# A change to a kernel

A Trainium2 kernel in raw Bass. Each change is traced through the code before it is run; then its result is given, and at the end why.

## The inputs

From the reference program:

~~~python
kernel_name = 'mk_macaron_d1_jaxref_r4_59a0f5'
~~~

The reference program's inputs, by name, type and shape:

~~~text
L0_attn_x: float32 [8, 1024, 256]
L0_attn_W: float32 [256, 256]
L0_attn_k_norm_w: float32 [16]
L0_attn_o_norm_w: float32 [256]
L0_attn_o_norm_b: float32 [256]
L0_attn_eta_raw: float32 [16]
L0_attn_lam_logit: float32 [16]
L0_ffn_wf: float32 [256, 256]
L0_ffn_uf: float32 [256, 256]
L0_ffn_bf: float32 [256]
L0_ffn_wi: float32 [256, 256]
L0_ffn_ui: float32 [256, 256]
L0_ffn_bi: float32 [256]
L0_ffn_wc: float32 [256, 256]
L0_ffn_uc: float32 [256, 256]
L0_ffn_bc: float32 [256]
L0_ffn_wo: float32 [256, 256]
L0_ffn_uo: float32 [256, 256]
L0_ffn_bo: float32 [256]
L0_ffn_in_c: float32 [256]
~~~

## The kernel

This version passes the check below. Parts that the changes do not touch are left out, as marked.

~~~python
from contextlib import ExitStack
import concourse.bass as bass
from concourse import mybir
F32 = mybir.dt.float32
I32 = mybir.dt.int32
ALU = mybir.AluOpType
ACT = mybir.ActivationFunctionType
AX = mybir.AxisListType
P = 128
B, L, D, H = 8, 1024, 256, 16
HD = D // H
KT = D // P
NB = L // P
C = 16
Q = 4
SETS = 4
LS = P // SETS
CHUNKS = L // 32
LN_EPS = 1e-5
RMS_EPS = 1.1920928955078125e-07
MAGIC = float(0x5F3759DF)
WF, WI, WC, WO, WS, UF, UI, UC, UO = range(9)
class Link:
    def __init__(self, eng, sem, base):
        self.eng, self.sem, self.at = eng, sem, base
    def __call__(self, ins):
        ins.then_inc(self.sem, 1)
        self.at = self.at + 1
        return self.at
    def wait(self):
        self.eng.wait_ge(self.sem, self.at)
    def wait_pos(self):
        wait_pos(self.eng, self.sem, self.at)
RSQRT_OPS = 11
LN_OPS = RSQRT_OPS + 1
def rsqrt(eng, link, y, x, a, src, eps, scale, ops):
    for k in ops:
        if k == 0:
            ins = eng.tensor_scalar(x, src, scale, eps, ALU.mult, ALU.add)
        elif k == 1:
            ins = eng.tensor_scalar(y.bitcast(I32), x.bitcast(I32), -0.5, MAGIC, ALU.mult, ALU.add)
        elif k % 3 == 2:
            ins = eng.tensor_tensor(a, y, y, ALU.mult)
        elif k % 3 == 0:
            ins = eng.scalar_tensor_tensor(out=a, in0=a, scalar=-0.5, in1=x, op0=ALU.mult, op1=ALU.mult)
        else:
            ins = eng.scalar_tensor_tensor(out=y, in0=a, scalar=1.5, in1=y, op0=ALU.add, op1=ALU.mult)
        link(ins)
        if k < ops[-1]:
            link.wait()
class LayerNorm:
    def __init__(self, stats, name, sem):
        self.x, self.a, self.rs, self.nm = (stats[:, k, :] for k in range(4))
        self.found, self.applied = sem(f"{name}_found"), sem(f"{name}_applied")
        self.bn_done = sem(f"{name}_bn_done")
    def stats_bn(self, dve, n, src, stats):
        link = Link(dve, self.bn_done, 16 * n)
        for b in range(8):
            link(dve.bn_stats(stats[:, b, 0:6], src[:, b, :]))
    def coefficients_bn(self, dve, n, stats):
        link = Link(dve, self.bn_done, 16 * n + 8)
        link.wait()
        for b in range(8):
            link(dve.bn_aggr(stats[:, b, 6:8], stats[:, b, 0:6]))
        link.wait()
        wait_pos(dve, self.applied, 8 * n)
        link = Link(dve, self.found, n * LN_OPS)
        rsqrt(dve, link, self.rs, self.x, self.a, stats[:, :, 7], LN_EPS, 1.0, range(RSQRT_OPS))
        link.wait()
        link(dve.scalar_tensor_tensor(out=self.nm, in0=stats[:, :, 6], scalar=-1.0, in1=self.rs,
                                      op0=ALU.mult, op1=ALU.mult))
    def apply(self, act, n, dst, src, tiles):
        act.wait_ge(self.found, (n + 1) * LN_OPS)
        for b in tiles:
            act.activation(dst[:, b, :], src[:, b, :], ACT.Identity, bias=self.nm[:, b:b + 1],
                           scale=self.rs[:, b:b + 1]).then_inc(self.applied, 1)
class Block:
    def __init__(self, n):
        self.n, self.p = n, n % 2
        self.real = 0 <= n < NB
        self.reuses = n >= 2
        self.landed = 16 * (n // 2 + 1)
        self.quarters_landed = 4 * self.landed
    def ahead(self, d):
        return Block(self.n + d)
def wait_pos(eng, sem, value):
    if value > 0:
        eng.wait_ge(sem, value)
class Bank:
    def __init__(self, k, ps, sem):
        self.ps, self.full, self.read = ps, sem(f"bank{k}_full"), sem(f"bank{k}_read")
PERIOD = {0: ([(2, "g3")], [(1, "ln2")]),
          1: ([(3, "ta4"), (2, "gt0")], [(2, "gt1"), (3, "ta5"), (2, "inv1"), (1, "apply")]),
          2: ([(1, "lt0"), (3, "ta6")], [(1, "lt1"), (2, "al"), (1, "square"), (2, "inv2")]),
          3: ([(3, "ta7"), (1, "v01")], [(1, "v23"), (2, "inv3"), (1, "sums")]),
          4: ([(2, "tt0")], [(2, "tt1"), (1, "rms"), (1, "key")]),
          5: ([(2, "ta0")], [(1, "keys"), (2, "ta1"), (-1, "ln1")]),
          6: ([(1, "kt0"), (2, "ta2")], [(1, "kt1"), (1, "km0"), (-1, "lc1")]),
          7: ([(1, "g0"), (-1, "ap0")], [(1, "g1"), (1, "km1"), (-1, "ap1")])}
LAST_GRAM, LAST_UNIT = [(1, "g2")], [(2, "ta3")]
GRAMS = ("g0", "g1", "g2", "g3")
UNITS = tuple(f"ta{m}" for m in range(8))
HOPS = 2 * CHUNKS
TILE = 8
SOLO = NB
JOIN = TILE * SOLO
FIRST_HOP = JOIN + 1
SECOND = JOIN + 2 * TILE
AT_POST = TILE
END = SECOND + TILE * NB + 3
def hop_at(i):
    s = i - FIRST_HOP
    return s if 0 <= s < HOPS else None
def pair_of(name):
    return (0, 1) if name.endswith("0") else (2, 3)
def fill_table():
    table, counts, turn, behind_hop, ahead_of_hop = {}, [0] * 8, {}, {}, {}
    last_hop = None
    def put(bank, *key):
        table[key] = (bank, counts[bank])
        counts[bank] += 1
        if bank >= 4:
            behind_hop[key] = last_hop
    def singles(banks, *keys):
        for key in keys:
            k = turn.get(banks, 0)
            put(banks[k % len(banks)], *key)
            turn[banks] = k + 1
    def pairs(banks, *keys):
        for key in keys:
            for par in range(2):
                put(banks[par], *key, par)
    def four(name, n, js=range(4)):
        return [(name, n, j) for j in js]
    def piece(name, n):
        if not 0 <= n < NB:
            return
        if name[:2] in ("gt", "tt", "lt", "kt"):
            singles((4, 5), *four(name[:2], n, pair_of(name)))
        elif name == "al":
            singles((4, 5), ("al", n))
        elif name in ("v01", "v23"):
            singles((4, 5), *four("v", n, (0, 1) if name == "v01" else (2, 3)))
        elif name in GRAMS:
            pairs((6, 7), ("g", n, int(name[1])))
        elif name in UNITS:
            m = int(name[2])
            put(6 + m % 2, "ta", n, m)
    singles((4, 5), *four("fr1", 0))
    for b in range(SOLO):
        for t in range(TILE):
            if t == 0 and b > 0:
                singles((4, 5), *four("fr1", b, (2, 3)))
            for behind, name in PERIOD[t][0]:
                piece(name, b - behind)
            if (b, t) == (0, 4):
                singles((4, 5), ("tab", 0))
            for behind, name in PERIOD[t][1]:
                piece(name, b - behind)
        for behind, name in LAST_GRAM:
            piece(name, b - behind)
        if b + 1 < NB:
            singles((4, 5), *four("fr1", b + 1, (0, 1)))
        for behind, name in LAST_UNIT:
            piece(name, b - behind)
        singles((4, 5), ("ct1", b))
    for i in range(JOIN, END):
# ... lines 168 to 171 left out
        if n < 0:
            for behind, name in PERIOD[t][0]:
                piece(name, b - behind)
        if hop_at(i) is not None:
            last_hop = hop_at(i)
            ahead_of_hop[last_hop] = list(counts)
        if n >= 0:
            for behind, name in PERIOD[t][0]:
                piece(name, b - behind)
        for behind, name in PERIOD[t][1]:
            piece(name, b - behind)
        if t == TILE - 1:
# ... lines 184 to 192 left out
def build(nc, x, weights, cols, rows, lanes, out):
    ctx = ExitStack()
    with ctx:
        def sb(name, shape):
            return ctx.enter_context(nc.sbuf_tensor(name, shape, F32))[:]
        def sem(name):
            return ctx.enter_context(nc.semaphore(name))
        x1_d = nc.dram_tensor("x1_scratch", (NB, P, B, D), F32).ap()
        xs_d = nc.dram_tensor("xs_scratch", (CHUNKS, P, LS * 32), F32).ap()
        kg_d = nc.dram_tensor("kg_scratch", (NB, P, 2 * P * HD), F32).ap()
        e_d = nc.dram_tensor("e_scratch", (2, P, P * HD), F32).ap()
        alpha_d = nc.dram_tensor("alpha_scratch", (NB, P, P), F32).ap()
# ... lines 205 to 226 left out
        alpha_l = sb("alpha_l", [P, P])
        rms = sb("rms", [P, P])
        BD = B * D
        io = sb("ffn_rows", [P, 4 * BD])
        def rows_of(k):
            return io[:, k * BD:(k + 1) * BD].rearrange("p (b d) -> p b d", b=B)
        def cols_of(v):
            return v.rearrange("p (k b c) -> p k b c", k=KT, b=B)
        xn, xt = rows_of(0), [rows_of(2), rows_of(3)]
        xn_flat = io[:, 0:BD]
        gates = [sb(f"gates{q}", [P, 3, D]) for q in range(2)]
# ... lines 238 to 250 left out
        key_rows = sb("key_rows", [P, BD])
# ... lines 252 to 259 left out
        psum = ctx.enter_context(nc.psum_tensor("ps", [P, 8 * 512], F32))[:]
        ps = [psum[:, 512 * k:512 * k + 512] for k in range(8)]
        bank = [Bank(k, ps[k], sem) for k in range(8)]
        FILL, BEHIND_HOP, AHEAD_OF_HOP = fill_table()
        z_done = sem("p2_z_done")
        def refill(pe, *key):
            k, o = FILL[key]
            wait_pos(pe, bank[k].read, o)
            if BEHIND_HOP.get(key) is not None:
                pe.wait_ge(z_done, SETS * min(BEHIND_HOP[key] + 1, HOPS - 1))
            return bank[k]
        def filled(eng, *key):
            k, o = FILL[key]
            eng.wait_ge(bank[k].full, o + 1)
            return bank[k]
        def emptied(eng, *key):
            k, o = FILL[key]
            eng.wait_ge(bank[k].read, o + 1)
        def by_turns(name):
            return [sem(f"{name}{p}") for p in range(2)]
        x_in = by_turns("p1_x_in")
        GATES = [(w, u, j * D + m * P, m) for w, u, j in ((WF, UF, 0), (WI, UI, 1)) for m in range(KT)]
        CAND = [(WC, UC, m * P, m) for m in range(KT)]
        XMM = [(0, w, col, m, k) for w, _, col, m in GATES for k in range(KT)] + \
              [(1, w, col, m, k) for w, _, col, m in CAND for k in range(KT)]
        CMM = [(0, u, col, m, k) for _, u, col, m in GATES for k in range(KT)] + \
              [(1, u, col, m, k) for _, u, col, m in CAND for k in range(KT)]
        NX, FI = len(XMM), len(GATES) * KT
        class Ffn:
            def __init__(self, tag, fr, ct, hs, solo, stats, xnT):
                self.fr, self.ct, self.hs = fr, ct, hs
                self.solo, self.xnT = solo, xnT
                self.ln = LayerNorm(stats, f"{tag}_ln", sem)
                self.fi_full, self.fi_read = sem(f"{tag}_fi_full"), sem(f"{tag}_fi_read")
                self.g_full, self.g_read = sem(f"{tag}_g_full"), sem(f"{tag}_g_read")
                self.products, self.c_done = sem(f"{tag}_fc_ig"), sem(f"{tag}_c_done")
                self.h_full = sem(f"{tag}_h_full")
                self.h_read, self.h_act, self.x_done = sem(f"{tag}_h_read"), sem(f"{tag}_h_act"), sem(f"{tag}_x_done")
            def fi_b(self, b):
                return [ps[0], ps[1]] if b.n < self.solo else [ps[0]]
            def g_b(self, b):
                return [ps[2], ps[3]] if b.n < self.solo else [ps[1]]
            def h_b(self, b):
                return [ps[0], ps[2], ps[1], ps[3]] if b.n < self.solo else [ps[0], ps[1], ps[0], ps[1]]
            def freed(self, b, t):
                return (3, 5)[t] if b.n < self.solo else 5
            def pe_front(self, pe, b, fills):
                for j in fills:
                    r, k = j // 2, j % 2
                    pe.wait_ge(self.ln.applied, 8 * b.n + 4 * r + 4)
                    dst = refill(pe, self.fr, b.n, j)
                    for e in range(4):
                        mm = pe.transpose(dst.ps[:, e * P:(e + 1) * P], xn[:, 4 * r + e, k * P:(k + 1) * P], ident)
                    mm.then_inc(dst.full, 1)
            def act_front(self, act, b, fills):
                for j in fills:
                    r, k = j // 2, j % 2
                    if j in (0, 2):
                        wait_pos(act, self.h_full, 4 * (b.n - len(self.xnT)) + 2 + j)
                    src = filled(act, self.fr, b.n, j)
                    act.copy(self.xnT[b.n % len(self.xnT)][:, k, 4 * r:4 * r + 4, :],
                             src.ps.rearrange("p (r c) -> p r c", r=4)).then_inc(src.read, 1)
            def act_apply(self, act, b, tiles):
                if b.n > 0:
                    filled(act, self.fr, b.n - 1, 3)
                self.ln.apply(act, b.n, xn, xt[b.p], tiles)
            def pe_step(self, pe, b, t, lo=0, hi=2 * NX):
                fi_b, g_b = self.fi_b(b), self.g_b(b)
# ... lines 328 to 330 left out
                for x in range(lo, hi):
# ... lines 332 to 334 left out
                    if x == 0:
# ... lines 336 to 338 left out
                        if t < turns:
                            wait_pos(pe, self.h_read, 5 * (b.n - 1) + self.freed(b, t))
                        else:
                            pe.wait_ge(self.fi_read, 8 * b.n + t - turns + 1)
                    if x == FI and t > 0:
                        wait_pos(pe, self.g_read, 8 * b.n + t - turns + 1)
                    if x == NX:
                        pe.wait_ge(self.c_done, 8 * b.n + t)
                    rhs = self.xnT[b.n % len(self.xnT)][:, k, t, :] if x < NX else cst[:, k * P:(k + 1) * P]
                    mm = pe.matmul(banks[g][:, col:col + P], wt[:, w, k, m * P:(m + 1) * P], rhs,
                                   start=(x in (0, FI)), stop=(k == KT - 1 and (t == 0 or x >= NX)),
                                   skip_group_check=True)
                    last = x + (NX if t == 0 else 0)
                    if last in (NX + FI - 1, 2 * NX - 1):
                        mm.then_inc(full[g], 1)
            def act_step(self, act, b, t, parts=(0, 1)):
                q = t % 2
                fi_b, g_b = self.fi_b(b), self.g_b(b)
                fi, gb = fi_b[t % len(fi_b)], g_b[t % len(g_b)]
                bias = bias0 if t == 0 else colv
                if 0 in parts:
                    act.wait_ge(self.fi_full, 8 * b.n + t + 1)
# ... lines 361 to 373 left out
            def dve_step(self, dve, b, t, parts=(0, 1)):
                q = t % 2
                if 0 in parts:
                    dve.wait_ge(self.fi_read, 8 * b.n + t + 1)
                    if t == 0:
                        for m in range(KT):
                            a = dve.tensor_scalar(fc[:, m * P:(m + 1) * P], gates[q][:, 0, m * P:(m + 1) * P],
                                                  colv[:, 3, m:m + 1], None, ALU.mult)
                    else:
                        dve.wait_ge(self.c_done, 8 * b.n + t)
                        a = dve.tensor_tensor(fc, gates[q][:, 0, :], cst, ALU.mult)
# ... lines 385 to 390 left out
            def pe_cterm(self, pe, b):
                pe.wait_ge(self.c_done, 8 * b.n + 8)
                dst = refill(pe, self.ct, b.n)
                for k in range(KT):
                    mm = pe.matmul(dst.ps[:, 0:D], cst[:, k * P:(k + 1) * P], wt[:, UO, k, :],
                                   start=(k == 0), stop=(k == KT - 1))
                mm.then_inc(dst.full, 1)
            def pe_h(self, pe, b, j):
                if j == 0:
                    pe.wait_ge(self.fi_read, 8 * b.n + 8)
                h_b = self.h_b(b)
                if h_b[j] is self.g_b(b)[-1]:
                    pe.wait_ge(self.g_read, 8 * b.n + 8)
                if j >= 2 and h_b[j] is h_b[j - 2]:
                    pe.wait_ge(self.h_read, 5 * b.n + j)
                for e in range(2):
                    for k in range(KT):
                        mm = pe.matmul(h_b[j][:, e * D:(e + 1) * D], self.xnT[b.n % len(self.xnT)][:, k, 2 * j + e, :], wt[:, WO, k, :],
                                       start=(e == 0 and k == 0), stop=(k == KT - 1), skip_group_check=True)
                mm.then_inc(self.h_full, 1)
            def dve_cterm(self, dve, b):
                src = filled(dve, self.ct, b.n)
                wait_pos(dve, self.h_read, 5 * b.n)
                dve.tensor_tensor(cterm, src.ps[:, 0:D], rowv[:, 0, :], ALU.add).then_inc(src.read, 1)
            def dve_h(self, dve, b, j):
                dve.wait_ge(self.h_full, 4 * b.n + j + 1)
                emptied(dve, self.ct, b.n)
                wait_pos(dve, self.x_done, 4 * b.n + j + 1 - len(self.hs))
                dve.tensor_tensor(self.hs[j % len(self.hs)], self.h_b(b)[j].rearrange("p (e d) -> p e d", e=2),
                                  cterm.unsqueeze(1).to_broadcast([P, 2, D]), ALU.add).then_inc(self.h_read, 2 if j == 0 else 1)
            def act_h(self, act, b, j):
                act.wait_ge(self.h_read, 5 * b.n + j + 2)
                h = self.hs[j % len(self.hs)]
                act.activation(h, h, ACT.Tanh).then_inc(self.h_act, 1)
            def dve_x(self, dve, b, j):
                dve.wait_ge(self.h_act, 4 * b.n + j + 1)
                v = xt[b.p][:, 2 * j:2 * j + 2, :]
                dve.scalar_tensor_tensor(out=v, in0=self.hs[j % len(self.hs)], scalar=0.5, in1=v,
                                         op0=ALU.mult, op1=ALU.add).then_inc(self.x_done, 1)
        ff = Ffn("f1", "fr1", "ct1", hs, SOLO, stats_buf[0], [cols_of(io[:, BD:2 * BD])])
        x_out = by_turns("p1_x_out")
        kg_out, xs_stored, alpha_out = sem("p1_kg_out"), sem("p1_xs_stored"), sem("p1_alpha_out")
        x1_in, o_out = by_turns("p2_x1_in"), by_turns("p2_out")
        ln2 = LayerNorm(stats_buf[1], "p1_ln2", sem)
        sq_done, ms_done, key_done, kg_done, halves, g_half, solved = (
            sem(f"p1_{k}") for k in ("sq_done", "ms_done", "key_done", "kg_done", "halves", "g_half", "solved"))
        KEY_OPS, KG_OPS = 2, 4
        MS_OPS = 1 + RSQRT_OPS
        SOLVE = 2 + 2 * (C - 2)
        xn2 = key_rows.rearrange("p (b d) -> p b d", b=B)
        xn2T = key_cols.rearrange("p (k b c) -> p k b c", k=KT, b=B)
        keyT = key_cols.rearrange("p (g t) -> p g t", t=P)
        keyTm = key_half.rearrange("p (e g t) -> p e g t", e=2, t=P)
        invT = inv_cols.rearrange("p (l w) -> p l w", w=2 * C)
        gram = key_rows.rearrange("p (l i) -> p l i", i=C)
        xs_rows = xs_out.rearrange("p (r t k) -> p r k t", r=2, t=32)
        inv4 = inv.rearrange("p (n j i) -> p n j i", j=C, i=C)
        def by_head(v):
            return v.rearrange("p (g d) -> p g d", d=HD)
        def kv_of(n):
            return kv[n % 2].rearrange("p (l w) -> p l w", w=2 * HD)
        def gram_of(f, par):
            gh, pp = f // 2, f % 2
            v = gram.rearrange("p (g r e) i -> p g r e i", r=4, e=2)
            return v[:, 8 * gh:8 * gh + 8, 2 * pp + par, :, :]
        def fills_of(name):
            return (0, 1) if name.endswith("01") else (2, 3)
        def prep_dve(dve, n, name):
            b = Block(n)
            link = Link(dve, ms_done, n * MS_OPS)
            if name == "ln2":
                dve.wait_ge(ff.x_done, 4 * (n + 1))
                ln2.stats_bn(dve, n, xt[b.p], bn_buf[0])
                ln2.coefficients_bn(dve, n, bn_buf[0])
            elif name == "ln1":
                dve.wait_ge(x_in[b.p], b.quarters_landed)
                ff.ln.stats_bn(dve, n, xt[b.p], bn_buf[3])
            elif name == "lc1":
                ff.ln.coefficients_bn(dve, n, bn_buf[3])
            elif name == "sums":
                dve.wait_ge(sq_done, n + 1)
                wait_pos(dve, key_done, KEY_OPS * n)
                link(dve.tensor_reduce(rms, by_head(key_half), AX.X, ALU.add))
            elif name == "rms":
                dve.wait_ge(ff.x_done, 4 * (n + 1))
                link = Link(dve, ms_done, n * MS_OPS + 1)
                link.wait()
                rsqrt(dve, link, rms, rms_x, rms_a, rms, RMS_EPS, 1.0 / HD, range(RSQRT_OPS))
            elif name == "key":
                dve.wait_ge(ms_done, (n + 1) * MS_OPS)
                filled(dve, "lt", n, 3)
                dve.wait_ge(sq_done, n + 1)
                dve.tensor_tensor(by_head(key_rows), by_head(key_rows), rms.unsqueeze(2).to_broadcast([P, P, HD]), ALU.mult).then_inc(key_done, 1)
            elif name == "keys":
                dve.wait_ge(key_done, KEY_OPS * n + 1)
                if n >= 2:
                    filled(dve, "ta", n - 2, 6)
                    filled(dve, "ta", n - 2, 7)
                dve.tensor_tensor(kv_of(n).rearrange("p (b h) w -> p b h w", h=H)[:, :, :, 0:HD], key_rows.rearrange("p (b h d) -> p b h d", h=H, d=HD),
                                  lam_tok.unsqueeze(1).unsqueeze(3).to_broadcast([P, B, H, HD]), ALU.mult).then_inc(key_done, 1)
            elif name in ("km0", "km1"):
                gh = int(name[2])
                emptied(dve, "kt", n, 2)
                emptied(dve, "kt", n, 3)
                if gh == 0:
                    dve.wait_ge(ms_done, n * MS_OPS + 1)
                else:
                    filled(dve, "g", n, 1, 0)
                    filled(dve, "g", n, 1, 1)
                for e in range(2):
                    dve.tensor_scalar(keyTm[:, e, :, :], keyT[:, 8 * gh:8 * gh + 8, :], w_mask[:, e:e + 1], None, ALU.mult).then_inc(halves, 1)
            elif name in GRAMS:
                f = int(name[1])
                for par in range(2):
                    dve.wait_ge(g_half, 8 * n + 2 * f + par + 1)
                    src = filled(dve, "g", n, f, par)
                    dve.scalar_tensor_tensor(out=gram_of(f, par),
                                             in0=src.ps.rearrange("p (g e i) -> p g e i", e=2, i=2 * C)[:, :, :, C:2 * C],
                                             scalar=mask[:, 1:2], in1=gram_of(f, par),
                                             op0=ALU.mult, op1=ALU.add).then_inc(src.read, 1)
        def prep_pool(pool, n, name):
            if name == "keys":
                wait_pos(pool, kg_out, 64 * n)
                pool.wait_ge(key_done, KEY_OPS * n + 1)
                for r in range(KG_OPS):
                    pool.tensor_tensor(kg_rows.rearrange("p (b h w) -> p b h w", h=H, w=2 * HD)[:, 2 * r:2 * r + 2, :, 0:HD],
                                       key_rows.rearrange("p (b h d) -> p b h d", h=H, d=HD)[:, 2 * r:2 * r + 2, :, :],
                                       g_tok.unsqueeze(1).unsqueeze(3).to_broadcast([P, 2, H, HD]), ALU.mult).then_inc(kg_done, 1)
        def prep_pe(pe, n, name):
            if name in ("lt0", "lt1"):
                if name == "lt0":
                    pe.wait_ge(ln2.applied, 8 * n + 4)
                else:
                    pe.wait_ge(ln2.applied, 8 * n + 8)
                for j in pair_of(name):
                    r, k = j // 2, j % 2
                    dst = refill(pe, "lt", n, j)
                    for e in range(4):
                        mm = pe.transpose(dst.ps[:, e * P:(e + 1) * P], xn2[:, 4 * r + e, k * P:(k + 1) * P], ident)
                    mm.then_inc(dst.full, 1)
            elif name in ("v01", "v23"):
                for j in fills_of(name):
                    if j == 0:
                        emptied(pe, "lt", n, 2)
                        emptied(pe, "lt", n, 3)
                    dst = refill(pe, "v", n, j)
                    for e in range(2):
                        for k in range(KT):
                            mm = pe.matmul(dst.ps[:, e * D:(e + 1) * D], xn2T[:, k, 2 * j + e, :], wt[:, WS, k, :],
                                           start=(e == 0 and k == 0), stop=(k == KT - 1), skip_group_check=True)
                    mm.then_inc(dst.full, 1)
            elif name in ("kt0", "kt1"):
                if name == "kt0":
                    pe.wait_ge(key_done, KEY_OPS * n + 1)
                for j in pair_of(name):
                    dst = refill(pe, "kt", n, j)
                    for e in range(4):
                        mm = pe.transpose(dst.ps[:, e * P:(e + 1) * P], key_rows[:, (4 * j + e) * P:(4 * j + e + 1) * P], ident)
                    mm.then_inc(dst.full, 1)
            elif name in GRAMS:
                gram_pe(pe, n, int(name[1]))
        def gram_pe(pe, n, f):
            gh, pp = f // 2, f % 2
            pe.wait_ge(halves, 4 * n + 2 * gh + 2)
            dst = [refill(pe, "g", n, f, par) for par in range(2)]
            mm = [None, None]
            for g in range(8):
                for q in range(Q):
                    for par in range(2):
                        row = slice(32 * (2 * pp + par), 32 * (2 * pp + par) + 32)
                        tok = slice(32 * q, 32 * q + 32)
                        mm[par] = pe.matmul(dst[par].ps[tok, 64 * g:64 * g + 64].rearrange("p (e i) -> p e i", e=2),
                                            keyT[row, 8 * gh + g, tok], keyTm[row, :, g, tok],
                                            start=True, stop=True, skip_group_check=True)
            for par in range(2):
                mm[par].then_inc(dst[par].full, 1)
        def prep_act(act, n, name):
            b = Block(n)
            if name == "apply":
                if n > 0:
                    filled(act, "gt", n - 1, 3)
                ln2.apply(act, n, xn2, xt[b.p], range(8))
            elif name in ("ap0", "ap1"):
                ff.act_apply(act, b, range(4 * int(name[2]), 4 * int(name[2]) + 4))
            elif name in ("lt0", "lt1"):
                for j in pair_of(name):
                    r, k = j // 2, j % 2
                    src = filled(act, "lt", n, j)
                    act.copy(xn2T[:, k, 4 * r:4 * r + 4, :], src.ps.rearrange("p (r c) -> p r c", r=4)).then_inc(src.read, 1)
            elif name == "square":
                act.activation(key_half, key_rows, ACT.Square).then_inc(sq_done, 1)
            elif name in ("v01", "v23"):
                for j in fills_of(name):
                    src = filled(act, "v", n, j)
                    if j == 0 and n >= 2:
                        filled(act, "ta", n - 2, 6)
                        filled(act, "ta", n - 2, 7)
                    act.copy(kv_of(n)[:, 32 * j:32 * j + 32, HD:2 * HD], by_head(src.ps)).then_inc(src.read, 1)
            elif name in ("kt0", "kt1"):
                for j in pair_of(name):
                    src = filled(act, "kt", n, j)
                    act.copy(keyT[:, 4 * j:4 * j + 4, :], src.ps.rearrange("p (g t) -> p g t", t=P)).then_inc(src.read, 1)
            elif name in GRAMS:
                f = int(name[1])
                if f == 0:
                    act.wait_ge(key_done, KEY_OPS * (n + 1))
                    act.wait_ge(kg_done, KG_OPS * (n + 1))
                for par in range(2):
                    src = filled(act, "g", n, f, par)
                    act.activation(gram_of(f, par), src.ps.rearrange("p (g e i) -> p g e i", e=2, i=2 * C)[:, :, :, 0:C],
                                   ACT.Copy, scale=mask[:, 0:1]).then_inc(g_half, 1)
        INV = {"inv1": range(C - 2, 10, -1), "inv2": range(10, 4, -1), "inv3": range(4, 0, -1)}
        def diagonal(v):
            return v.rearrange("p n j i -> p n (j i)")[:, :, 0:C * C:C + 1]
        def invT_of(a, j):
            return invT.rearrange("p l w -> p w l")[:, C * a + 4 * j:C * a + 4 * j + 4, :]
        def xs_of(m):
            kh, par = m // 2 % 2, m % 2
            return xs_rows[:, par, 16 * kh:16 * kh + 16, :]
        def solve_dve(dve, n, name):
            base = n * SOLVE
            if name in ("gt0", "gt1"):
                for j in pair_of(name):
                    src = filled(dve, "gt", n, j)
                    dve.tensor_tensor(inv.rearrange("p (n j i) -> p i n j", j=C, i=C)[:, 4 * j:4 * j + 4, :, :],
                                      src.ps.rearrange("p (i n j) -> p i n j", i=4, j=C),
                                      mt.rearrange("p j i -> p i j")[:, 4 * j:4 * j + 4, :].unsqueeze(2).to_broadcast([P, 4, 8, C]),
                                      ALU.mult).then_inc(src.read, 1)
            if name == "gt1":
                link = Link(dve, solved, base)
                emptied(dve, "gt", n, 2)
                emptied(dve, "gt", n, 3)
                link(dve.tensor_scalar(alpha_l.rearrange("p (n i) -> p n i", i=C), diagonal(inv4), sc[:, 3:4], 1.0, ALU.mult, ALU.add))
                link.wait()
                link(dve.memset(diagonal(inv4), 1.0))
            for m in INV.get(name, ()):
                link = Link(dve, solved, base + 2 + 2 * (C - 2 - m))
                w = C - 1 - m
                v = prod[:, 0:8 * m * w].rearrange("p (n j i) -> p n j i", n=8, i=w)
                link.wait()
                link(dve.tensor_tensor(v, inv4[:, :, 0:m, m:m + 1].to_broadcast([P, 8, m, w]),
                                       inv4[:, :, m:m + 1, m + 1:C].to_broadcast([P, 8, m, w]), ALU.mult))
                link.wait()
                link(dve.tensor_tensor(inv4[:, :, 0:m, m + 1:C], inv4[:, :, 0:m, m + 1:C], v, ALU.add))
            if name in ("tt0", "tt1"):
                if n > 0:
                    filled(dve, "ta", n - 1, 6)
                    filled(dve, "ta", n - 1, 7)
                for j in pair_of(name)[1:]:
                    src = filled(dve, "tt", n, j)
                    for a in range(2):
                        ins = dve.tensor_scalar(invT_of(a, j), src.ps.rearrange("p (i l) -> p i l", i=4), mask[:, a:a + 1], None, ALU.mult)
                    ins.then_inc(src.read, 1)
            if name in UNITS and int(name[2]) % 2 == 1:
                m = int(name[2])
                src = filled(dve, "ta", n, m)
                wait_pos(dve, xs_stored, 32 * (2 * n + m // 4))
                dve.tensor_scalar(xs_of(m), src.ps.rearrange("p (k t) -> p k t", t=32), w_x, None, ALU.mult).then_inc(src.read, 1)
        def solve_act(act, n, name):
            if name == "al":
                src = filled(act, "al", n)
                wait_pos(act, alpha_out, 16 * n)
                act.copy(alpha[:, 2, :], src.ps[:, 0:P]).then_inc(src.read, 1)
            if name in ("tt0", "tt1"):
                if n > 0:
                    filled(act, "ta", n - 1, 6)
# ... lines 657 to 667 left out
        def solve_pe(pe, n, name):
            if name in ("gt0", "gt1"):
                emptied(pe, "g", n, 3, 0)
                emptied(pe, "g", n, 3, 1)
                v = gram.rearrange("p l i -> p i l")
                for j in pair_of(name):
# ... lines 674 to 676 left out
                    mm.then_inc(dst.full, 1)
            if name == "al":
                pe.wait_ge(solved, n * SOLVE + 1)
                dst = refill(pe, "al", n)
                pe.transpose(dst.ps[:, 0:P], alpha_l, ident).then_inc(dst.full, 1)
            if name in ("tt0", "tt1"):
                pe.wait_ge(solved, (n + 1) * SOLVE)
                v = inv.rearrange("p (t i) -> p i t", i=C)
# ... lines 685 to 707 left out
        def blocks(count):
            return [Block(i) for i in range(count)]
        def pieces(eng, b, names, prep, solve):
            for behind, name in names:
                if 0 <= b.n - behind < NB:
                    prep(eng, b.n - behind, name)
                    solve(eng, b.n - behind, name)
        def nothing(eng, n, name):
            return None
        def store_x1(sp, b, quarters):
            for j in quarters:
                sp.wait_ge(ff.x_done, 4 * b.n + j + 1)
                sp.dma_start(x1_d[b.n][:, 2 * j:2 * j + 2, :], xt[b.p][:, 2 * j:2 * j + 2, :]).then_inc(x_out[b.p], 16)
        def load_x(sp, b, quarters):
            for j in quarters:
                sp.wait_ge(ln2.applied, 8 * (b.n - 2) + 2 * j + 2)
                sp.wait_ge(x_out[b.p], b.ahead(-2).quarters_landed)
                sp.dma_start(xt[b.p][:, 2 * j:2 * j + 2, :], x_v[b.n][:, 2 * j:2 * j + 2, :]).then_inc(x_in[b.p], 16)
        def store_kg(sp, b, quarters):
            for j in quarters:
                part = slice(j * 2 * BD // 4, (j + 1) * 2 * BD // 4)
                sp.wait_ge(kg_done, KG_OPS * b.n + j + 1)
                sp.dma_start(kg_d[b.n][:, part], kg_rows[:, part]).then_inc(kg_out, 16)
        def store_alpha(sp, b):
            emptied(sp, "al", b.n)
            sp.dma_start(alpha_d[b.n], alpha[:, 2, :]).then_inc(alpha_out, 16)
        def store_xs(sp, b, qp):
            for m in range(4 * qp, 4 * qp + 4):
                emptied(sp, "ta", b.n, m)
            for r in range(2):
                sp.dma_start(xs_d[Q * b.n + 2 * qp + r], xs_out[:, r * C * LS * 2:(r + 1) * C * LS * 2]).then_inc(xs_stored, 16)
        def transfers(sp, b, t):
# ... lines 740 to 746 left out
            if t == 2 and prep.real and not prep.ahead(2).real:
                sp.wait_ge(ln2.applied, 8 * (prep.n + 1))
                sp.wait_ge(x_out[prep.p], prep.quarters_landed)
                sp.dma_start(xt[prep.p], x1_d[prep.n + 2 - NB]).then_inc(x1_in[prep.p], 16)
            if t == 3 and solve.real:
                store_alpha(sp, solve)
            if t in (6, 7) and prep.real:
                store_kg(sp, prep, (2 * t - 12, 2 * t - 11))
        def first_sp(sp):
            for b in blocks(SOLO):
                for t in range(TILE):
                    wait_pos(sp, ff.c_done, 8 * b.n + t)
                    transfers(sp, b, t)
        def first_dve(dve):
            for b in blocks(SOLO):
                for t in range(8):
                    pieces(dve, b, PERIOD[t][0], prep_dve, solve_dve)
                    ff.dve_step(dve, b, t)
                    if b.n == 0:
                        tables_dve(dve, t)
                    if t == 0 and b.ahead(-1).real:
                        for j in (2, 3):
                            ff.dve_x(dve, b.ahead(-1), j)
                    pieces(dve, b, PERIOD[t][1], prep_dve, solve_dve)
                pieces(dve, b, LAST_GRAM + LAST_UNIT, prep_dve, solve_dve)
                ff.dve_cterm(dve, b)
# ... lines 773 to 778 left out
        def first_pool(pool):
            for b in blocks(SOLO):
                for t in range(8):
                    pieces(pool, b, PERIOD[t][1], prep_pool, nothing)
        def first_pe(pe):
            for b in blocks(SOLO):
                for t in range(8):
                    ff.pe_step(pe, b, t, 0, NX)
                    if t == 0 and b.n > 0:
                        ff.pe_front(pe, b, (2, 3))
                    pieces(pe, b, PERIOD[t][0], prep_pe, solve_pe)
                    ff.pe_step(pe, b, t, NX, 2 * NX)
                    if (b.n, t) == (0, 4):
                        tables_pe(pe)
                    pieces(pe, b, PERIOD[t][1], prep_pe, solve_pe)
                ff.pe_h(pe, b, 0)
                pieces(pe, b, LAST_GRAM, prep_pe, solve_pe)
# ... lines 796 to 802 left out
        def first_act(act):
            for b in blocks(SOLO):
                for t in range(8):
                    if t == 0 and b.n > 0:
                        ff.act_front(act, b, (2, 3))
                    pieces(act, b, PERIOD[t][0], prep_act, solve_act)
                    ff.act_step(act, b, t)
                    if t == 0 and b.n > 0:
                        for j in (2, 3):
                            ff.act_h(act, b.ahead(-1), j)
                    pieces(act, b, PERIOD[t][1], prep_act, solve_act)
                pieces(act, b, LAST_GRAM, prep_act, solve_act)
                if b.ahead(1).real:
# ... lines 816 to 823 left out
        E_BANK = ps[3]
        S_BANKS = psum[:, 4 * 512:8 * 512].rearrange("p (k w) -> p k w", w=SETS * HD)
        POST_OPS = 3 * B
# ... lines 827 to 832 left out
        def load_xs(sp, s):
            j, a = divmod(s, 2)
            wait_pos(sp, ks_full, s - 1)
            sp.wait_ge(xs_stored, 32 * (j // 2 + 1))
            sp.dma_start(xsb[:, 2 * C * LS * a:2 * C * LS * a + C * LS], xs_d[j][:, C * LS * a:C * LS * (a + 1)]).then_inc(xs_in[a], 16)
        def load_kg(sp, s):
            j, a = divmod(s, 2)
            n, q = j // Q, j % Q
            wait_pos(sp, kte_full, s - 1)
            sp.wait_ge(kg_out, 64 * (n + 1))
            tok = 32 * q + C * a
            for g in range(Q):
                sp.dma_start(kgb[32 * g + C * a:32 * g + C * a + C, a, :],
                             kg_d[n][tok:tok + C, 8 * P * g:8 * P * (g + 1)]).then_inc(kg_in[a], 16)
# ... lines 847 to 873 left out
        def hop_act(act, s):
            j, a = divmod(s, 2)
            act.wait_ge(ks_full, s + 1)
            wait_pos(act, aligned[a], 16 * Q * j)
            act.copy(es[a], E_BANK).then_inc(e_done, 1)
        def state_of(v, c):
            return v[32 * c:32 * c + HD, :, HD * c:HD * c + HD]
        def by_act(s):
            return range(2, SETS)
        def state_act(act, s):
            if s == HOPS - 1:
                return
            act.wait_ge(kte_full, s + 1)
            for c in by_act(s):
                act.copy(state_of(zbd, c), state_of(S_BANKS, c)).then_inc(z_done, 1)
        def state_dve(dve, s):
            if s == HOPS - 1 or len(by_act(s)) == SETS:
                return
            dve.wait_ge(kte_full, s + 1)
            for c in range(SETS):
                if c not in by_act(s):
                    dve.tensor_copy(state_of(zbd, c), state_of(S_BANKS, c)).then_inc(z_done, 1)
        def hop_sp(sp, s):
            j, a = divmod(s, 2)
            n, q = j // Q, j % Q
            if q == 0 and a == 0:
                wait_pos(sp, y_in, 16 * (n - 1))
            sp.wait_ge(e_done, s + 1)
            for g in range(Q):
                tok = slice(32 * q + C * a, 32 * q + C * a + C)
                sp.dma_start(e_d[n % 2, tok, 4 * P * g:4 * P * (g + 1)],
                             es[a][32 * g + C * a:32 * g + C * a + C, :]).then_inc(aligned[a], 16)
        def post_of(i):
            n, u = divmod(i - FIRST_HOP - AT_POST, TILE)
            return (Block(n), u) if 0 <= n < NB else (None, None)
        def post_dve(dve, i):
            b, u = post_of(i)
# ... lines 911 to 913 left out
            if u == 1:
# ... lines 915 to 921 left out
                ln3.stats_bn(dve, n, xn, bn_buf[1])
            elif u == 2:
                ln3.coefficients_bn(dve, n, bn_buf[1])
            elif u == 5:
                dve.wait_ge(post_done, POST_OPS * (n + 1))
                fg.ln.stats_bn(dve, n, xt[b.p], bn_buf[2])
                fg.ln.coefficients_bn(dve, n, bn_buf[2])
        def post_act(act, i, half):
            b, u = post_of(i)
            if b is None:
                return
            tiles = range(4 * half, 4 * half + 4)
            if u == 3:
                ln3.apply(act, b.n, xn, xn, tiles)
            elif u == 6:
                fg.ln.apply(act, b.n, xn, xt[b.p], tiles)
        def post_pool(pool, i):
            b, u = post_of(i)
# ... lines 940 to 942 left out
            if u == 2:
                pool.wait_ge(x1_in[p], b.landed)
                for r in range(8):
                    pool.tensor_tensor(xt[p][:, r, :], xt[p][:, r, :], rowv[:, 2, :], ALU.add).then_inc(post_done, 1)
            if u == 3:
                for r in range(8):
                    pool.wait_ge(ln3.applied, 8 * n + r + 1)
                    pool.tensor_tensor(xn[:, r, :], xn[:, r, :], rowv[:, 1, :], ALU.mult).then_inc(post_done, 1)
                    pool.wait_ge(post_done, POST_OPS * n + 8 + 2 * r + 1)
                    pool.tensor_tensor(xt[p][:, r, :], xt[p][:, r, :], xn[:, r, :], ALU.add).then_inc(post_done, 1)
        def step_of(i):
            b, t = divmod(i - SECOND, TILE)
            return (Block(b), t) if 0 <= b < NB else (None, t)
        def ending(i):
            b, t = divmod(i - SECOND, TILE)
            return Block(b - 1) if t == 0 and 1 <= b <= NB else None
        def starting(i):
            b, t = step_of(i + 1)
            return b if b is not None and t == 0 else None
        def period_of(i, part):
            b, t = divmod(i, TILE)
            return Block(b), PERIOD[t][part]
        def second_pe(pe):
            for i in range(JOIN, END):
# ... lines 967 to 977 left out
                if b is None:
                    pieces(pe, *period_of(i, 0), prep_pe, solve_pe)
                else:
                    fg.pe_step(pe, b, t, *((0, NX) if t == 0 else (NX, NX + FI)))
                    if t == 0:
                        fg.pe_front(pe, b, (3,))
                if s is not None:
                    hop_update_pe(pe, s)
                if b is not None:
# ... lines 987 to 991 left out
                    if t < 7:
                        fg.pe_step(pe, b, t + 1, FI, NX)
                    else:
                        fg.pe_h(pe, b, 0)
                pieces(pe, *period_of(i, 1), prep_pe, solve_pe)
# ... lines 997 to 1005 left out
        def second_act(act):
            for i in range(JOIN, END):
# ... lines 1008 to 1013 left out
                if b is None:
                    pieces(act, *period_of(i, 0), prep_act, solve_act)
                else:
                    if t == 0:
                        fg.act_front(act, b, (2,))
# ... lines 1019 to 1044 left out
        def second_dve(dve):
            for i in range(JOIN, END):
# ... lines 1047 to 1054 left out
                if b is not None:
                    fg.dve_step(dve, b, t, (0,))
                else:
                    pieces(dve, *period_of(i, 0), prep_dve, solve_dve)
                if s is not None:
# ... lines 1060 to 1078 left out
        def second_pool(pool):
            for i in range(JOIN, END):
                post_pool(pool, i)
                pieces(pool, *period_of(i, 1), prep_pool, nothing)
        def second_sp(sp):
# ... lines 1084 to 1086 left out
            for i in range(JOIN, END):
# ... lines 1088 to 1090 left out
                if u == 0:
# ... lines 1092 to 1094 left out
                    if n == 0:
                        filled(sp, "fr1", NB - 1, 3)
                    else:
                        filled(sp, "fr2", n - 1, 3)
                    sp.dma_start(xn_flat, e_d[n % 2]).then_inc(y_in, 16)
# ... lines 1100 to 1109 left out
                if t == 1 and n >= 0:
                    sp.wait_ge(fg.x_done, 4 * (n + 1))
                    sp.dma_start(out_v[n], xt[n % 2]).then_inc(o_out[n % 2], 16)
                if t == 2 and n >= 0 and n + 2 < NB:
                    sp.wait_ge(o_out[n % 2], Block(n).landed)
                    sp.dma_start(xt[n % 2], x1_d[n + 2]).then_inc(x1_in[n % 2], 16)
            for p in range(2):
                sp.wait_ge(o_out[p], 16 * (NB // 2))
# ... lines 1118 to 1120 left out
        def tables_dve(dve, t):
            if t == 0:
# ... lines 1123 to 1138 left out
                link(dve.memset(mt, 0.0))
            elif t == 1:
                link = Link(dve, cs, TAB_OPS)
                link.wait()
# ... lines 1143 to 1171 left out
                for a in range(2):
                    link(dve.tensor_copy(kgb[:, a, :].rearrange("p (l w) -> p l w", w=2 * HD)[:, :, 0:HD],
                                         unit[1 - a].unsqueeze(1).to_broadcast([P, LS, HD])))
            elif t == 4:
                link = Link(dve, cs, TAB_OPS + C + 18)
                src = filled(dve, "tab", 0)
# ... lines 1178 to 1190 left out
        TAB_OPS = 1 + 4 + 2 * (C - 1) + 4
        sc8 = sb("sc8", [P, 8])
        def tables_pe(pe):
            dst = refill(pe, "tab", 0)
            pe.wait_ge(cs, TAB_OPS)
            for k in range(3):
                mm = pe.transpose(dst.ps[:, k * P:(k + 1) * P], spread3[k], ident)
            mm.then_inc(dst.full, 1)
        with nc.Block() as block:
            @block.sync
            def _(sp):
                for p in range(2):
                    for j in range(4):
                        sp.dma_start(xt[p][:, 2 * j:2 * j + 2, :], x_v[p][:, 2 * j:2 * j + 2, :]).then_inc(x_in[p], 16)
                sp.dma_start(colv[:], cols).then_inc(v_in, 16)
                sp.dma_start(lanev[:], lanes).then_inc(v_in, 16)
                sp.dma_start(rowv[:], rows.rearrange("(o r) d -> o r d", o=1).to_broadcast([P, 4, D])).then_inc(v_in, 16)
                for w in range(9):
                    sp.dma_start(wt[:, w], weights[w].rearrange("(k p) m -> p k m", p=P)).then_inc(w_in, 16)
            @block.gpsimd
            def _(pool):
                nc.gpsimd.memset(ident[:], 0.0).then_inc(id_z, 1)
                pool.wait_ge(id_z, 1)
                nc.gpsimd.affine_select(out=ident[:], in_=ident[:], compare_op=ALU.not_equal, fill=1.0, base=0,
                                        pattern=[[-1, P]], channel_multiplier=1).then_inc(id_d, 1)
            @block.scalar
            def _(act):
                act.wait_ge(v_in, 48)
                nc.scalar.activation(sc[:, 0:1], lanev[:, 0:1], ACT.Sigmoid).then_inc(ca, 1)
                nc.scalar.activation(sc[:, 1:2], lanev[:, 1:2], ACT.Tanh).then_inc(ca, 1)
                ff.act_apply(act, Block(0), range(8))
                ff.act_front(act, Block(0), range(4))
            @block.tensor
            def _(pe):
                pe.wait_ge(w_in, 16 * 9)
                pe.wait_ge(v_in, 48)
                for g, u in enumerate((UF, UI, UC)):
                    for m in range(KT):
                        for k in range(KT):
                            mm = pe.matmul(ps[0][:, g * KT + m:g * KT + m + 1], wt[:, u, k, m * P:(m + 1) * P],
                                           colv[:, 3, k:k + 1], start=(k == 0), stop=(k == KT - 1))
                mm.then_inc(cu, 1)
                pe.wait_ge(id_d, 1)
                ff.pe_front(pe, Block(0), range(4))
            @block.vector
            def _(dve):
                dve.wait_ge(ca, 2)
                prep_dve(dve, 0, "ln1")
                prep_dve(dve, 0, "lc1")
                dve.wait_ge(cu, 1)
                dve.tensor_tensor(bias0[:], ps[0][:, 0:3 * KT].rearrange("p (g m) -> p g m", m=KT),
                                  colv[:, 0:3, :], ALU.add).then_inc(cs, 1)
        with nc.Block() as block:
            @block.sync
            def _(sp):
                first_sp(sp)
                second_sp(sp)
            @block.vector
            def _(dve):
                first_dve(dve)
                second_dve(dve)
            @block.gpsimd
            def _(pool):
                first_pool(pool)
                second_pool(pool)
            @block.scalar
            def _(act):
                first_act(act)
                second_act(act)
            @block.tensor
            def _(pe):
                first_pe(pe)
                second_pe(pe)
def kernel(**a):
# ... lines 1265 to 1270 left out
    arrays = {
# ... lines 1272 to 1275 left out
        "rows": np.ascontiguousarray(np.stack([g[f + "bo"], g["L0_attn_o_norm_w"], g["L0_attn_o_norm_b"],
                                               np.tile(g["L0_attn_k_norm_w"], H)])),
        "lanes": np.ascontiguousarray(np.stack([np.tile(g["L0_attn_lam_logit"], B),
                                                np.tile(g["L0_attn_eta_raw"], B)]).T),
    }
    nc = bacc.Bacc("TRN2", target_bir_lowering=False, num_devices=1)
    args = [nc.dram_tensor(k, v.shape, mybir.dt.from_np(v.dtype), kind="ExternalInput").ap()
            for k, v in arrays.items()]
    out = nc.dram_tensor("out_0", (B, L, D), F32, kind="ExternalOutput").ap()
# ... lines 1285 to 1288 left out
~~~

## The check

Each version is built for the chip and then run in the instruction-level simulator with its race detector on. The run must end, and the outputs must be finite and agree with the reference within bounds. A version can fail by a data race, a semaphore race, a deadlock, NaN or inf, wrong values, a read of memory that it has not written, or a refusal by the build. The simulator fills memory that was never written with NaN and refuses most reads of bytes that still belong to an earlier tile. The race detector takes semaphore waits and drains, with what follows from them, as order. Queue order serves between TensorE's matmuls and transposes, except in the row-tile case below; on another engine it does not order a compute instruction's write after an earlier compute instruction's read, whatever the distance. It also counts as data races, when nothing orders them, two engines on one PSUM bank and 32-partition quadrant, reads included; two matmuls from different row tiles of one tiling mode into one bank and quadrant; and two Pool instructions in which different Q7 cores both read or both write the same 16 partitions, the cores being counted from each operand's start partition. A wait on an engine's compute instruction covers its earlier compute instructions. Most reads of SBUF or PSUM bytes last written under another tensor's name are refused, padding included.

## Change 1, to the kernel above

~~~diff
--- before.py
+++ after.py
@@ -89,14 +89,14 @@
 class Bank:
     def __init__(self, k, ps, sem):
         self.ps, self.full, self.read = ps, sem(f"bank{k}_full"), sem(f"bank{k}_read")
-PERIOD = {0: ([(2, "g3")], [(1, "ln2")]),
-          1: ([(3, "ta4"), (2, "gt0")], [(2, "gt1"), (3, "ta5"), (2, "inv1"), (1, "apply")]),
-          2: ([(1, "lt0"), (3, "ta6")], [(1, "lt1"), (2, "al"), (1, "square"), (2, "inv2")]),
-          3: ([(3, "ta7"), (1, "v01")], [(1, "v23"), (2, "inv3"), (1, "sums")]),
-          4: ([(2, "tt0")], [(2, "tt1"), (1, "rms"), (1, "key")]),
-          5: ([(2, "ta0")], [(1, "keys"), (2, "ta1"), (-1, "ln1")]),
-          6: ([(1, "kt0"), (2, "ta2")], [(1, "kt1"), (1, "km0"), (-1, "lc1")]),
-          7: ([(1, "g0"), (-1, "ap0")], [(1, "g1"), (1, "km1"), (-1, "ap1")])}
+PERIOD = {0: ([(2, "g3")], [(2, "gt0"), (1, "ln2")]),
+          1: ([(3, "ta4")], [(2, "gt1"), (1, "lc2"), (3, "ta5"), (1, "apa")]),
+          2: ([(2, "inv1"), (3, "ta6"), (1, "apb")], [(1, "lt0"), (2, "al"), (1, "square"), (2, "inv2")]),
+          3: ([(1, "lt1"), (3, "ta7")], [(1, "v01"), (1, "sums"), (2, "inv3")]),
+          4: ([(1, "v23")], [(2, "tt0"), (1, "rms"), (1, "key")]),
+          5: ([(2, "tt1"), (-1, "ln1")], [(1, "keys"), (2, "ta0")]),
+          6: ([(1, "kt0"), (2, "ta1"), (-1, "lc1")], [(1, "kt1"), (2, "ta2"), (1, "km0"), (-1, "ap0")]),
+          7: ([(1, "g0"), (-1, "ap1")], [(1, "g1"), (1, "km1")])}
 LAST_GRAM, LAST_UNIT = [(1, "g2")], [(2, "ta3")]
 GRAMS = ("g0", "g1", "g2", "g3")
 UNITS = tuple(f"ta{m}" for m in range(8))
@@ -461,6 +461,7 @@
             if name == "ln2":
                 dve.wait_ge(ff.x_done, 4 * (n + 1))
                 ln2.stats_bn(dve, n, xt[b.p], bn_buf[0])
+            elif name == "lc2":
                 ln2.coefficients_bn(dve, n, bn_buf[0])
             elif name == "ln1":
                 dve.wait_ge(x_in[b.p], b.quarters_landed)
@@ -566,10 +567,10 @@
                 mm[par].then_inc(dst[par].full, 1)
         def prep_act(act, n, name):
             b = Block(n)
-            if name == "apply":
+            if name in ("apa", "apb"):
                 if n > 0:
                     filled(act, "gt", n - 1, 3)
-                ln2.apply(act, n, xn2, xt[b.p], range(8))
+                ln2.apply(act, n, xn2, xt[b.p], range(4) if name == "apa" else range(4, 8))
             elif name in ("ap0", "ap1"):
                 ff.act_apply(act, b, range(4 * int(name[2]), 4 * int(name[2]) + 4))
             elif name in ("lt0", "lt1"):
~~~

### Trace

1. The diff, hunk by hunk.
 - `PERIOD` rows: `gt0` moves to t=0 part 1, `inv1` to t=2 part 0, `lt0` to t=2 part 1, `lt1` to t=3 part 0. `v01`, `v23`, `tt0`, `tt1`, `ta0`, `ta1`, `ta2`, `ln1`, `lc1`, `ap0` and `ap1` shift by about half a step, and `sums` and `inv3` change places. PSUM banks 4 to 7 are touched through `FILL`, which is built from the same table.
 - `prep_dve`: `ln2` is split into `ln2` (statistics) and `lc2` (coefficients), touching `bn_buf[0]`, `bn_done` and `found`.
 - `prep_act`: `apply` is split into `apa` (tiles 0..3 of `xn2`) and `apb` (tiles 4..7), incrementing `ln2.applied`.

2. New names. `apa` and `apb` are handled in `prep_act`, `lc2` in `prep_dve`, and no remaining table entry says `apply`. In block b, DVE runs `ln2` for n=b-1 at t=0 and `lc2` at t=1. `coefficients_bn` waits for `16*n + 8` on `bn_done`: for n=0 that is 8 after eight `bn_stats`. The aggregates bring it to 16. `found` then reaches `(n+1)*12`, which `apply` awaits. The split keeps its counts.

3. Do `apa` and `apb` overwrite the gram of the block before? `gram`, `xn2` and `key_rows` are the same bytes. Both keep `filled(act, "gt", n - 1, 3)`. At b=2, n=1, that is the fill of gt 0,3, issued by PE at t=1 part 1. `gt1` does not depend on `apa`. PE reads the gram in gt 0..3 in queue order, so the wait covers them. This closes, and shows no cycle.

4. `gt0` at t=0 part 1. PE waits `emptied(pe, "g", n, 3, 0)` and the same for parity 1. DVE empties g3 in t=0 part 0, before its own `gt0`. ACT's half of g3 is also in part 0. Each engine has passed its producer before its consumer.

5. `lt0`, `lt1` and `v01`. PE order: `lt0` at t=2 part 1, `lt1` at t=3 part 0, `v01` at t=3 part 1. ACT copies in the same places. `v01` waits `emptied(pe, "lt", n, 2)` and 3, already issued on ACT. `key` on DVE at t=4 waits `filled(dve, "lt", n, 3)` and `sq_done`, so its in-place write of `key_rows` follows both the transposes and the square.

6. Units and inverse. `ta7` of b-3 is at t=3 part 0, and `tt0` of b-2 at t=4 part 1 waits for fills of ta n-1, 6 and 7. ACT `v01` for n=b-1 waits `filled(act, "ta", n - 2, 7)`, with n-2=b-3, issued in the preceding part. `inv1`, `inv2` and `inv3` keep their order, each entering through `link.wait()`. PE's `tt0` waits `solved` at `(n+1)*SOLVE`, reached at t=3. The storage of `prod` is in lines left out, so an alias there cannot be judged.

7. What orders `square` after the writes of `xn2`? The lines are `act.activation(key_half, key_rows, ACT.Square)` with no wait of its own, and in `apply` `act.activation(dst[:, b, :], ...)`, both on ACT. Formerly ACT ran apply, `lt0`, then `lt1`, then `square`. The `lt1` copies waited for PE transposes that had waited `pe.wait_ge(ln2.applied, 8 * n + 8)`. That chain ordered all eight tile writes before the square.

8. Now the ACT order in block b is: `apb` at t=2 part 0, `act_step(2)`, the `lt0` copies, `al`, `square`. The `lt1` copies come after, at t=3. The `lt0` transposes wait only `8 * n + 4`, which is met by `apa` alone. Direct cover for tiles 4..7 is gone.

9. Can another wait cover `apb` indirectly? Take a middle block, b=2. The `al` fill of n=0 takes the bank after lt 1,0 and lt 1,1 in the alternation of banks 4 and 5, so it reuses the bank of lt 1,0. `refill` makes PE wait for `src.read` from ACT's copy of lt 1,0, an ACT instruction later than `apb`. ACT's `filled(act, "al", n)` then waits for that PE transpose. As a wait covers earlier instructions of an engine, `apb` is ordered before `square` at b=2 and in later first-phase blocks by this path.

10. First trip, b=1, n=0: `al` has n=-1, so `pieces` skips it. ACT runs `apb` (applied 5..8), `act_step(1, 2)`, the copies of lt 0,0 and lt 0,1, then `square`. The two lt fills take banks 4 and 5 after fr1 1,2 and fr1 1,3, which ACT read at t=0. Their refills therefore wait for ACT work earlier than `apb`. PE's other wait is `applied >= 4`. Neither covers values 5..8.

11. Does `act_step` at t=2 close it? The printed wait is `fi_full >= 8*1 + 3 = 11`. PE's front part waits on `fi_read` for an earlier step, and its recurrent part on `c_done >= 10`, the result of DVE step 1. Step 1 depends on ACT's gates of step 1, older than `apb`. The remainder of `act_step` is left out. Gate production for step 2 needs PE sums, and DVE consumes the gates. Nothing printed makes ACT wait within step 2 for a consumer of its own step-2 output.

12. Does ACT queue order suffice for this read after write? The Trainium skill's VectorE page reports stale reads of a ScalarE accumulator output used by the next op, and treats same-engine read-after-write as needing a semaphore. Here some ACT instructions intervene, but the detector takes waits and drains as order. The code itself waits for its own far-off results, as in `dve.wait_ge(key_done, KEY_OPS * n + 1)` before `keys`. So the `key_rows` columns of tiles 4..7, bytes 4096..8191 of each partition, are read by `square` unordered after `apb`'s writes.

13. Other places, briefly. `square` overwriting `key_half` follows PE's g3 of n-1, through the gt wait in `apa`. `km0` still waits for the kt copies and for `sums`. `ln1` moved earlier still waits for the four quarter loads, while `load_x` waits for ln2 tiles, done by t=2. `lc1` stays after `ln1`, and `ap0` and `ap1` stay after `lc1`. No cycle shows in the printed order. The hidden parts of `transfers` and of the second phase are not judged.

14. Weighing. The one fault is the lost `applied >= 8n + 8` order in front of `square`, first exposed at b=1, where no `al` round trip stands in. It rests on the unseen half of `act_step` containing no round trip, which its data flow makes likely. The forecast is a data race on `key_rows` between `apb` and `square`.

Verdict before the run: it fails with a data race (chance of passing: 17 in 100).

### Result

The version failed with a data race.

~~~text
RaceCondition: Single-core race (core 0)
READ(key_rows) without proper synchronization with prior op WRITE(key_rows) which is Activation instruction #95, but this READ is only synchronized with Activation instructions through #94.
Prior Instruction I-6327 : ACT Activation wait:S[p1_ln2_found]>=12 out=[dt.float32@key_rows_set+1024:[[2048, 128], [1, 256]]] in=[dt.float32@ffn_rows_set+5120:[[8192, 128], [1, 256]], dt.float32@ln_stats1_set+28:[[32, 128], [1, 1]], dt.float32@ln_stats1_set+20:[[32, 128], [1, 1]], 0] func=ActivationFunctionType.Identity  update:S[p1_ln2_applied]++1
Current Instruction I-6344 : ACT Activation out=[dt.float32@key_half_set:[[2048, 128], [1, 2048]]] in=[dt.float32@key_rows_set:[[2048, 128], [1, 2048]], 0, 1, 0] func=ActivationFunctionType.Square  update:S[p1_sq_done]++1
~~~

## Why change 1 failed

Another version passed the same check. Against the failing version:

~~~diff
--- before.py
+++ after.py
@@ -579,6 +579,7 @@
                     src = filled(act, "lt", n, j)
                     act.copy(xn2T[:, k, 4 * r:4 * r + 4, :], src.ps.rearrange("p (r c) -> p r c", r=4)).then_inc(src.read, 1)
             elif name == "square":
+                act.wait_ge(ln2.applied, 8 * (n + 1))
                 act.activation(key_half, key_rows, ACT.Square).then_inc(sq_done, 1)
             elif name in ("v01", "v23"):
                 for j in fills_of(name):
~~~

The rule, from the check and the message, is that ACT queue order does not order a read after an earlier write; a wait or an explicit drain must cover it. The message names the pair at n=0. The write is `apb` tile 4 (`key_rows` offset 1024 = 4·256, source `xt[0]`, `found` >= 12), ACT #95. The reader, `act.activation(key_half, key_rows, ACT.Square)`, is covered only through #94.

In the kernel before the change, both lt copies preceded `square`. The `lt1` copies waited on PE transposes issued after `pe.wait_ge(ln2.applied, 8 * n + 8)`. The new table puts `lt1` after `square`, and `lt0` transposes wait only for `8 * n + 4`, which `apa` meets. At b=1 `al` has n=-1 and is skipped, so no other round trip covers `apb`.

The added `act.wait_ge(ln2.applied, 8 * (n + 1))` requires 8 at n=0, thus all eight tile writes. It is a real cure.

Chip harm is unclear. The Trainium skill's VectorE page measured stale same-engine reads between consecutive instructions, a ScalarE accumulator case among them, and names one intervening DVE op as removing it. Here the lt copies, at least, stand between on ACT, and that spacing is not measured. Not run on a chip.

The trace in hindsight. Steps 7 to 10 decided it: the `lt1` chain moved behind `square`, and b=1 lacks the `al` round trip. The recount agrees: `applied` 5..8 for `apb`, `fi_full` 8+3=11, `c_done` 10, bytes 4096..8191. Step 11 rested on the left-out part of `act_step`; coverage ending at #94, directly before the first `apb` write, settles that nothing there supplied cover. The bank argument of step 9 for b=2 follows from the printed `fill_table` lines, but no run shows it separately. Step 6's doubt about `prod` storage stays on unseen lines, though the passing version has the same table and passed the check.

To carry over. When a schedule table is reordered, list for each instruction without its own wait the earlier pieces whose round trip through another engine covered its same-engine inputs. Check this also on the first block, where pieces of older blocks are skipped.
